# First score tile in plain fp32, with a new schedule for the first FFN's gathers, the layer-norm steps and the next batch's transposes

A Trainium2 kernel in raw Bass, reviewed for correctness before it was run.

## The reference

~~~python
import numpy as np
import jax
import jax.numpy as jnp
def _softmax(x, axis=-1):
    return jax.nn.softmax(x, axis=axis)
def _gelu(x):
    return jax.nn.gelu(x, approximate=True)
def _silu(x):
    return jax.nn.silu(x)
def _sigmoid(x):
    return jax.nn.sigmoid(x)
def _layernorm(x, axis=-1, eps=1e-05):
    m = jnp.mean(x, axis=axis, keepdims=True)
    v = jnp.var(x, axis=axis, keepdims=True)
    return (x - m) / jnp.sqrt(v + eps)
def _scatter_add(tgt, idx, src, axis=0):
    return tgt.at[idx].add(src)
def _segment_sum(src, seg, n):
    return jax.ops.segment_sum(src, seg, n)
kernel_name = 'mk_macaron_d1_jaxref_r8_7b21a2'
def setup_inputs(seed: int=0):
    np.random.seed(seed)
    _w = jnp.asarray
    def _L0_attn_setup():
        import jax, jax.numpy as jnp
        import numpy as np
        HIDDEN = 256
        N_HEADS = 16
        N_KV_HEADS = 4
        HEAD_DIM = 128
        THETA = 10000.0
        MASK_NEG = -2.3819763e+38
        def apply_rotary_emb(x, theta=THETA):
            B, S, H, D = x.shape
            half = D // 2
            freqs = 1.0 / theta ** (jnp.arange(0, D, 2, dtype=jnp.float32) / D)
            ang = jnp.arange(S, dtype=jnp.float32)[:, None] * freqs[None, :]
            cos = jnp.cos(ang)[None, :, None, :]
            sin = jnp.sin(ang)[None, :, None, :]
            xf = x.astype(jnp.float32)
            x1, x2 = (xf[..., :half], xf[..., half:])
            real = x1 * cos - x2 * sin
            imag = x1 * sin + x2 * cos
            return jnp.concatenate([real, imag], axis=-1).astype(x.dtype)
        key = jax.random.key(seed)
        k1, k2, k3 = jax.random.split(key, 3)
        B, S = (2, 256)
        lim_qkv = 1.0 / np.sqrt(HIDDEN)
        lim_o = 1.0 / np.sqrt(N_HEADS * HEAD_DIM)
        x = jax.random.normal(k1, (B, S, HIDDEN), dtype=jnp.float32)
        Wqkv = jax.random.uniform(k2, (HIDDEN, (N_HEADS + 2 * N_KV_HEADS) * HEAD_DIM), minval=-lim_qkv, maxval=lim_qkv, dtype=jnp.float32)
        Wo = jax.random.uniform(k3, (N_HEADS * HEAD_DIM, HIDDEN), minval=-lim_o, maxval=lim_o, dtype=jnp.float32)
        return {'x': x, 'Wqkv': Wqkv, 'Wo': Wo}
    _L0_attn_in = _L0_attn_setup()
    def _L0_ffn_setup():
        import jax, jax.numpy as jnp
        import numpy as np
        B, T, D, F, E, K = (2, 128, 256, 96, 16, 2)
        key = jax.random.key(seed)
        k0, k1, k2, k3, k4 = jax.random.split(key, 5)
        scale = 0.02
        return {'x': jax.random.normal(k0, (B, T, D), dtype=jnp.float32), 'router_w': jax.random.normal(k1, (D, E), dtype=jnp.float32) * scale, 'gate_w': jax.random.normal(k2, (E, D, F), dtype=jnp.float32) * scale, 'up_w': jax.random.normal(k3, (E, D, F), dtype=jnp.float32) * scale, 'down_w': jax.random.normal(k4, (E, F, D), dtype=jnp.float32) * scale}
    _L0_ffn_in = _L0_ffn_setup()
    _d = {'L0_attn_x': _L0_attn_in['x'], 'L0_attn_Wqkv': _L0_attn_in['Wqkv'], 'L0_attn_Wo': _L0_attn_in['Wo'], 'L0_ffn_router_w': _L0_ffn_in['router_w'], 'L0_ffn_gate_w': _L0_ffn_in['gate_w'], 'L0_ffn_up_w': _L0_ffn_in['up_w'], 'L0_ffn_down_w': _L0_ffn_in['down_w']}
    _x0 = _d['L0_attn_x']
    _d['L0_attn_x'] = jax.random.normal(jax.random.fold_in(jax.random.key(seed), 1), (4, 512, 256), dtype=_x0.dtype)
    del _x0
    return _d
def reference(L0_attn_x, L0_attn_Wqkv, L0_attn_Wo, L0_ffn_router_w, L0_ffn_gate_w, L0_ffn_up_w, L0_ffn_down_w):
    def _L0_attn_ref(x, Wqkv, Wo):
        import jax, jax.numpy as jnp
        import numpy as np
        HIDDEN = 256
        N_HEADS = 16
        N_KV_HEADS = 4
        HEAD_DIM = 128
        THETA = 10000.0
        MASK_NEG = -2.3819763e+38
        def apply_rotary_emb(x, theta=THETA):
            B, S, H, D = x.shape
            half = D // 2
            freqs = 1.0 / theta ** (jnp.arange(0, D, 2, dtype=jnp.float32) / D)
            ang = jnp.arange(S, dtype=jnp.float32)[:, None] * freqs[None, :]
            cos = jnp.cos(ang)[None, :, None, :]
            sin = jnp.sin(ang)[None, :, None, :]
            xf = x.astype(jnp.float32)
            x1, x2 = (xf[..., :half], xf[..., half:])
            real = x1 * cos - x2 * sin
            imag = x1 * sin + x2 * cos
            return jnp.concatenate([real, imag], axis=-1).astype(x.dtype)
        B, S, _ = x.shape
        q_size = N_HEADS * HEAD_DIM
        kv_size = N_KV_HEADS * HEAD_DIM
        g = N_HEADS // N_KV_HEADS
        xqkv = x @ Wqkv
        xq = xqkv[..., :q_size].reshape(B, S, N_HEADS, HEAD_DIM)
        xk = xqkv[..., q_size:q_size + kv_size].reshape(B, S, N_KV_HEADS, HEAD_DIM)
        xv = xqkv[..., q_size + kv_size:].reshape(B, S, N_KV_HEADS, HEAD_DIM)
        xq = apply_rotary_emb(xq)
        xk = apply_rotary_emb(xk)
        xk = jnp.repeat(xk, g, axis=2)
        xv = jnp.repeat(xv, g, axis=2)
        scale = HEAD_DIM ** (-0.5)
        scores = jnp.einsum('bqhd,bkhd->bhqk', xq, xk) * scale
        causal_add = jnp.triu(jnp.full((S, S), MASK_NEG, dtype=jnp.float32), k=1)
        scores = scores + causal_add[None, None]
        probs = jax.nn.softmax(scores, axis=-1)
        attn = jnp.einsum('bhqk,bkhd->bqhd', probs, xv).reshape(B, S, q_size)
        return attn @ Wo
    def _L0_ffn_ref(x, router_w, gate_w, up_w, down_w):
        import jax, jax.numpy as jnp
        import numpy as np
        B, T, D, F, E, K = (2, 128, 256, 96, 16, 2)
        scores = jnp.einsum('btd,de->bte', x, router_w).astype(jnp.float32)
        probs = jax.nn.softmax(scores, axis=-1)
        routing_weights, routing_idx = jax.lax.top_k(probs, K)
        routing_weights = routing_weights / jnp.sum(routing_weights, axis=-1, keepdims=True)
        routing_weights = routing_weights.astype(x.dtype)
        one_hot = jax.nn.one_hot(routing_idx, E, dtype=x.dtype)
        combine = jnp.einsum('btk,btke->bte', routing_weights, one_hot)
        g = jnp.einsum('btd,edf->ebtf', x, gate_w)
        u = jnp.einsum('btd,edf->ebtf', x, up_w)
        h = jax.nn.silu(g) * u
        expert_out = jnp.einsum('ebtf,efd->ebtd', h, down_w)
        out = jnp.einsum('ebtd,bte->btd', expert_out, combine)
        return out
    x = L0_attn_x
    x = x + 0.5 * _L0_ffn_ref(_layernorm(x, axis=-1), L0_ffn_router_w, L0_ffn_gate_w, L0_ffn_up_w, L0_ffn_down_w)
    x = x + _L0_attn_ref(_layernorm(x, axis=-1), L0_attn_Wqkv, L0_attn_Wo)
    x = x + 0.5 * _L0_ffn_ref(_layernorm(x, axis=-1), L0_ffn_router_w, L0_ffn_gate_w, L0_ffn_up_w, L0_ffn_down_w)
    return x
_drawn_inputs = setup_inputs
def setup_inputs(seed=0):
    import zlib
    import numpy as np
    out = dict(_drawn_inputs(seed))
    spreads = {}
    factors = {'L0_ffn_router_w': 8.0,
     'L0_ffn_gate_w': 7.789,
     'L0_ffn_up_w': 7.719,
     'L0_ffn_down_w': 7.69}
    for name, (base, spread) in spreads.items():
        noise = np.random.default_rng([zlib.crc32(name.encode()), seed]).standard_normal(out[name].shape)
        drawn = base * np.exp(spread * noise) if base else spread * noise
        out[name] = jnp.asarray(drawn.astype(out[name].dtype))
    for name, factor in factors.items():
        out[name] = (out[name] * factor).astype(out[name].dtype)
    return out
~~~

## The kernel before

This version passed the check below.

Parts that the change does not touch are left out, as marked.

~~~python
from contextlib import ExitStack
import concourse.bass as bass
import numpy as np
from concourse import mybir
F32 = mybir.dt.float32
F32R = mybir.dt.float32r
BF16 = mybir.dt.bfloat16
I32 = mybir.dt.int32
ALU = mybir.AluOpType
ACT = mybir.ActivationFunctionType
AX_X = mybir.AxisListType.X
P = 128
EPS = 1e-5
class Pool:
    def __init__(self, z, p, n, b0, b1, tiles, halves):
        self.p, self.n, self.b0, self.b1, self.tiles, self.halves = p, n, b0, b1, tiles, halves
        self.nt = (b1 - b0) * z.T
        self.t0 = b0 * z.T
        self.nh = self.nt // 2
        self.tokens = n * z.N + self.t0
        self.ns = z.E - 1 + -(-(2 * self.nt * P - (z.E - 1)) // P)
        self.end = tiles + self.ns
# ... lines 23 to 39 left out
def program(nc, A, z, ctx):
    B, S, D, E, F, T, K, G, KV, N = z.B, z.S, z.D, z.E, z.F, z.T, z.K, z.G, z.KV, z.N
# ... lines 42 to 46 left out
    MT = max(q.nt for q in pools)
    NFIRST = pools[1].end
    def sb(name, shape, dt, at=ctx):
        return at.enter_context(nc.sbuf_tensor("sb_" + name, shape, dt))
    def sem(name):
        return ctx.enter_context(nc.semaphore(name))
# ... lines 53 to 75 left out
    RW = D + 1
    with ExitStack() as own:
        sb("wF_below", [P, 40, 512], F32, own)
        lxC = sb("lxC", [P, 1, 512], F32, own)
        C = routing(own, "C")
# ... lines 81 to 97 left out
    with ExitStack() as own:
# ... lines 99 to 101 left out
        O = routing(own, "O")
# ... lines 103 to 112 left out
    ps = ctx.enter_context(nc.psum_tensor("ps", [P, 8, 512], F32))
    xs = [nc.dram_tensor(f"xs{n}", (pools[n].ns * P, RW), F32) for n in range(2)]
    xs += [xs[1], xs[0]]
    ys = [nc.dram_tensor(f"ys{q.p}", (q.ns * P, D), F32) for q in pools]
    RING, XR, FR, GR = 8, 10, 4, 16
# ... lines 118 to 188 left out
    UB = KV * T
    PB = KV * T * (T + 1) // 2
    SBANK, TBANK, OBANK, WBANK, JBANK = 0, 3, 5, 6, 7
# ... lines 192 to 196 left out
    def bank_before(m):
        M = UB * G
        return next(d for d in range(1, 9) if bank_of((m - d) % M) == bank_of(m % M))
    KCOL, VCOL, VALUES = G, G + 1, G + 2
    LAST_GROUP = UB - T
    LN_GROUP = KV - 2
    ORDER = {
# ... lines 204 to 214 left out
        pt_lo,-2,2 x_add2,-3,0 max,0,0 recip,-1,0 max,0,1 pt_lo,-1,0 x_add,-3,1 a_lo,-2,0 x_add2,-3,1 pt_lo,-1,1
        Jd,0,4 max,0,2 max,0,3 pt_lo,-1,2 x_add,-2,0 max,1,0 x_add2,-2,0 pt_lo,-1,3 recip,0,0 max,1,1 Jd,0,0
        x_add,-2,1 x_add2,-2,1 max,1,2 a_lo,-1,0 pt_lo,0,0 max,1,3 max,2,0 Jd,0,1 x_add,-1,0 recip,1,0
        x_add2,-1,0 max,2,1 max,2,2 pt_lo,1,0 x_add,-1,1 a_lo,0,0 x_add2,-1,1 Jd,0,2 max,2,3 pt_lo,1,1 x_add,0,0
        x_add2,0,0 max,3,0 recip,2,0 Jd,0,3 x_add,0,1 x_add2,0,1 max,3,1 pt_lo,2,0 a_lo,1,0 max,3,2 pt_lo,2,1
        max,3,3 Jd,0,6 x_add,1,0""",
        "pool": """
        PM,0,4 PL,0,4 PM,0,0 PL,0,0 PM,0,1 PL,0,1 PM,0,2 PL,0,2 PM,0,3 PL,0,3""",
    }
    ORDER_LAST = {
# ... lines 225 to 229 left out
        "act": """
        pt_hi,-1,0 exp,0,0 exp,0,1 a_hi,-2,0 pt_hi,-1,1 pt_hi,-1,2 exp,0,2 exp,0,3 pt_hi,-1,3 exp,1,0 pt_hi,0,0
        exp,1,1 a_hi,-1,0 exp,1,2 exp,1,3 exp,2,0 a_hi,0,0 pt_hi,1,0 pt_hi,1,1 exp,2,1 exp,2,2 exp,2,3 a_hi,1,0
        exp,3,0 pt_hi,2,0 exp,3,1 pt_hi,2,1 exp,3,2 pt_hi,2,2 exp,3,3 pt_hi,3,0 a_hi,2,0 pt_hi,3,1 pt_hi,3,2
        pt_hi,3,3 a_hi,3,0""",
        "dve": """
        pt_lo,-2,2 x_add2,-3,0 max,0,0 recip,-1,0 max,0,1 pt_lo,-1,0 x_add,-3,1 a_lo,-2,0 x_add2,-3,1 pt_lo,-1,1
        max,0,2 pt_lo,-1,2 max,0,3 x_add,-2,0 max,1,0 x_add2,-2,0 recip,0,0 pt_lo,-1,3 x_add,-2,1 max,1,1
        x_add2,-2,1 pt_lo,0,0 max,1,2 a_lo,-1,0 max,1,3 max,2,0 x_add,-1,0 recip,1,0 x_add2,-1,0 a_lo,0,0
        pt_lo,1,0 x_add,-1,1 max,2,1 x_add2,-1,1 max,2,2 pt_lo,1,1 max,2,3 x_add,0,0 max,3,0 x_add2,0,0
        recip,2,0 max,3,1 a_lo,1,0 x_add,0,1 pt_lo,2,0 x_add2,0,1 pt_lo,2,1 max,3,2 max,3,3 x_add,1,0 x_add2,1,0
        pt_lo,2,2 recip,3,0 x_add,1,1 x_add2,1,1 pt_lo,3,0 a_lo,2,0 pt_lo,3,1 pt_lo,3,2 x_add,2,0 x_add2,2,0
        pt_lo,3,3 x_add,2,1 x_add2,2,1 a_lo,3,0 x_add,3,0 x_add2,3,0 x_add,3,1 x_add2,3,1""",
        "pool": "",
    }
    def group_order(engine, g, table=None):
        out, due = [], carried.get((engine, g - 1), [])
        for item in (table or ORDER)[engine].split():
            what, unit, n = item.split(",")
            k, n = int(unit) + g * T, int(n)
            out.append((what, k, n))
            due = [(wait - 1, w) for wait, w in due]
            if what == "recip" and 0 <= k - LN_FROM < LN_STEPS:
                out.append(("ln", k, k - LN_FROM))
            if g == LN_GROUP and what in ("J", "Ja", "Jd") and n == VALUES:
                due = [(after, (what, k, -1 - kk)) for kk, after in enumerate(AX_AFTER[what])]
            out += [w for wait, w in due if wait == 0]
            due = [(wait, w) for wait, w in due if wait > 0]
        carried[engine, g] = due
        return out
    AX_AFTER = {"J": (2, 4), "Ja": (1, 3), "Jd": (1, 3)}
    LN_STEPS = 8
    LN_FROM = LAST_GROUP - 1 - LN_STEPS
    carried = {}
    order = [(k, n) for g in range(KV) for w, k, n in group_order("pe", g) if w == "J"]
    JN = len(order)
    JB = JN, (G + 1) * KV, JN - KV
    FIRST = [KCOL, *range(G), VCOL, VALUES]
    def task_count(k, col):
        more, k = divmod(k, UB)
        n = order.index((k, col))
        ropes = sum(0 <= c < VCOL for _, c in order[:n])
        dv = sum(c != VCOL for _, c in order[:n])
        return G + 3 + more * JB[0] + n, G + 1 + more * JB[1] + ropes, G + 2 + more * JB[2] + dv
    def first_counts(r):
        return [r, min(r, G + 1), min(r, G + 1)]
    def counts_of(b, k, col, counts):
        return counts or [JB[i] * b + v for i, v in enumerate(task_count(k, col))]
# ... lines 278 to 282 left out
    def bank_of_task(k, c):
        return JBANK if k >= 0 or c[0] % 2 == 0 else OBANK
    def rope_slot(col):
        return FIRST.index(col) % 2
    def slot_left(col):
        return 0 if col == KCOL else 1
    def projected(g):
        return G + 3 + JN * (B - 1) + sum(n >= 0 and k < g * T for k, n in order)
    PT_SLOT, A_SLOT, ODD, EVEN, XH = 0, 8, 12, 24, 36
    def set_base(g):
        return EVEN if g % 2 == 0 else ODD
    def q_at(g, h, part):
        return wF[:, set_base(g) + 2 * h + part]
    def k_at(g, part):
        return wF[:, set_base(g) + 2 * G + part]
    def v_at(g, part):
        return wF[:, set_base(g) + 2 * G + 2 + part]
    def pT_at(n, part):
        return wF[:, PT_SLOT + 2 * (n % 4) + part]
    def a_at(k, part):
        return wF[:, A_SLOT + 2 * (k % 2) + part]
    def xh_at(kk):
        return wF[:, XH + kk]
    def xl_at(kk):
        return wF[:, XH + K + kk]
    def qkv_w(g, col, k, part):
        at = (col % 2) * D + k * P
        return wA[:, 2 * (3 * g + col // 2) + part, at:at + P]
    def wo_w(g, h, part):
        hq = G * g + h
        at = (hq % 2) * D
        return wA[:, 2 * (z.UQ + hq // 2) + part, at:at + D]
    SCALE = float(P) ** -0.5
    HP = P // 2
    wF_flat = wF_raw[:].rearrange("p a c -> p (a c)")
    wA_flat = wA_raw[:].rearrange("p a c -> p (a c)")
    GU_AT, DN_AT = (0, 12 * 512), (12 * 512, EVEN * 512)
# ... lines 320 to 340 left out
    ROUTE = [O, O, C, O]
# ... lines 342 to 368 left out
    LOGBANKS = (2, 5, JBANK, 5)
# ... lines 370 to 391 left out
    GU_PARTS, DN_PARTS = 4, 2
    W_LANDED = 16 * (GU_PARTS + DN_PARTS)
    def zero_parts(n):
        cols, most = pools[n].ns * RW, (4 * 512, 512)[n]
        return [(at, min(most, cols - at)) for at in range(0, cols, most)]
    def head_of(engine):
        return [(w, k, n) for w, k, n in group_order(engine, 0) if k >= 0]
    def spread(items, extra, start=0.0, end=1.0):
        items = list(items)
        L = len(items)
        at = [int(L * (start + (end - start) * j / max(len(extra), 1))) for j in range(len(extra))]
        for j, (a, e) in enumerate(zip(at, extra)):
            items.insert(a + j, e)
        return items
    SPLIT_LATE = {"act": (0.3, 0.6), "dve": (0.5, 0.8)}
    GATHERS = {(0, 1): range(16, 20), (0, 2): range(20, 24), (0, 3): range(24, 28), (1, 1): range(28, 32)}
    def turn_of(engine, b):
        out = []
        for g in range(1, KV + 1):
            items = group_order(engine, g)
            if b < B - 1 and g == 1 and engine == "pool":
                items = items + [("power", 0, 3 + b)]
            if b == B - 2 and g == KV and engine == "pool":
                items = spread(items, [("power", 0, B + 2)], 0.35, 0.4)
            if (b, g) in GATHERS and engine == "pool":
                items = spread(items, [("gather", 0, j) for j in GATHERS[b, g]], 0.0, 1.0)
            if (b, g) == (0, 1) and engine in ("act", "dve"):
                items = spread(items, [("weights", 0, u) for u in range(LATE, z.UA)], *SPLIT_LATE[engine])
            if b == B - 2 and g == KV:
                items = third_pool(engine, g - KV, items)
            out += items
        return out
    SECOND = 3
    EARLY_ROWS = 7
    SHARES = {
        "pe": {},
        "act": {0: [(0.6, 0.8, range(7))], 1: [(0.0, 0.05, range(7, 8)), (0.7, 0.8, range(12, 16))]},
        "dve": {0: [(0.05, 0.15, range(8)), (0.15, 0.2, range(8, 10)), (0.5, 0.55, range(10, 12))],
                1: [(0.05, 0.15, range(18, 22)), (0.15, 0.2, range(22, 24)), (0.6, 0.65, range(24, 26))],
                2: [(0.72, 1.0, range(30, 37))], 3: [(0.06, 0.18, range(37, 41))]},
        "pool": {3: [(0.0, 0.0, range(12 + SECOND))]},
    }
    AFTER = {
# ... lines 435 to 438 left out
        "dve": {1: {"max,1,1": 14, "max,2,0": 15, "x_add2,-1,1": 16, "x_add2,0,0": 17},
                2: {"max,1,1": 28, "max,2,0": 29}},
        "pool": {},
    }
    LOGIT_AFTER = [(1, -1, 3), (1, 0, 0), (1, 1, 0), (1, 1, 1), (2, -1, 3), (2, 0, 0)]
# ... lines 444 to 446 left out
    def third_tile(h):
        g, i, j = LOGIT_AFTER[h]
        return (B - 1) * PB + tiles_before(g * T + i) + j
    def third_pool(engine, g, items):
        due = [(int(len(items) * (start + (end - start) * j / len(steps))), n)
               for start, end, steps in SHARES[engine].get(g, []) for j, n in enumerate(steps)]
# ... lines 453 to 459 left out
        return out + [("third", 0, step) for place, step in due if place >= len(items)]
    def tail_of(engine):
        out = []
        for g in range(1, KV):
# ... lines 464 to 487 left out
    LOAD_FROM, SPLIT_FROM, LATE = 1, 9, z.UA - 2
# ... lines 489 to 502 left out
    ADD_FROM = 7
    def gathered(j):
        return wF_flat[:, (j % GR) * D:(j % GR + 1) * D]
    NORMS = [O["rs"][:, :, pools[p].t0:pools[p].t0 + pools[p].nt] for p in (0, 1)] + [rs[:]] * B
    NORMS += [C["rs"][:, :, 0:2 * T], C["rs"][:, :, 2 * T:MT], O["rs"][:, :, 0:T]]
    NORMS = list(enumerate(NORMS))
    chain = {"n": 0, "norms": 0}
    block = ctx.enter_context(nc.Block())
    def gate_up_weights(engine, n):
        width = E * z.GU // GU_PARTS
        for i in range(GU_PARTS):
            engine.dma_start((wF_flat, wA_flat)[n][:, GU_AT[n] + i * width:GU_AT[n] + (i + 1) * width],
                             A["wgu"][:, i * width:(i + 1) * width]).then_inc(w_in[n], 16)
    def down_weights(engine, n):
        width = E * D // DN_PARTS
        for i in range(DN_PARTS):
# ... lines 519 to 521 left out
    def _(sp):
# ... lines 523 to 526 left out
        def zero_tiles(n):
            rows = xs[n][:].rearrange("(p r) d -> p (r d)", p=P)
            for at, width in zero_parts(n):
                sp.dma_start(rows[:, at:at + width], zeros(width)).then_inc(zero_out[n], 16)
        def load_tile(q, s):
            at = q.tiles + s
# ... lines 533 to 537 left out
        def store_tile(q, s):
            at = q.tiles + s
            sp.wait_ge(y_evac, at + 1)
            sp.dma_start(ys[q.p][s * P:(s + 1) * P, :], yo(at)).then_inc(y_out[at % RING], 16)
        def tiles(first, second):
            loads = [(first, s) for s in range(first.ns)] + [(second, s) for s in range(second.ns)]
            out = 0
# ... lines 545 to 574 left out
        rank_constants(pools[2])
        sp.wait_ge(proj_done, projected(KV - 1))
        gate_up_weights(sp, 1)
        sp.wait_ge(pv_done, (B - 1) * PB + tiles_before(LAST_GROUP))
        down_weights(sp, 1)
        sp.wait_ge(wo_done, (G // 2) * ((B - 1) * UB + 2 * T))
# ... lines 581 to 589 left out
    def _(act):
# ... lines 591 to 595 left out
        def weights(u):
            hi, rest, raw = unit(u)
            act.wait_ge(raw_in[u], 16)
            nc.scalar.activation(hi, raw, ACT.Copy).then_inc(w_hi, 1)
        def normalise(q, j):
            act.wait_ge(ln_done, 1 if q.p < 2 else 2 if j < 2 * T else 3)
# ... lines 602 to 608 left out
        def lx_copy(q, h):
            at = q.halves + h
            act.wait_ge(lt_done, at + 1)
            if at >= 2:
                act.wait_ge(logit_done, at if q.p == 2 else at - 1)
            nc.scalar.activation(lx(q, h), ps[:, lx_bank(q, h)], ACT.Copy).then_inc(lx_done, 1)
        def gap_exp(q):
            act.wait_ge(gap_done, q.p + 1)
            nc.scalar.activation(gap(q, 1), gap(q, 0), ACT.Exp).then_inc(gexp_done, 1)
        def xt_copy(s):
            act.wait_ge(xt_ps, s + 1)
            nc.scalar.activation(xT[:, s % 2], x_at(s), ACT.Copy).then_inc(xt_done, 1)
        def silu(s):
            act.wait_ge(gu_done, s + 1)
            nc.scalar.activation(sg[:, s % 2], gu_ps(s)[:, 0:F], ACT.Silu).then_inc(silu_done, 1)
        def h_copy(s):
            act.wait_ge(ht_ps, s + 1)
            if s >= 2:
                act.wait_ge(y_ps, s - 1)
            nc.scalar.activation(hT[0:F, s % 2], h_at(s), ACT.Copy).then_inc(ht_done, 1)
        def first_head(i):
            if i in (23, 24):
                kk = i - 23
                act.wait_ge(a0T_done, 1)
                nc.scalar.activation(xh_at(kk), ps[:, A0BANKS[kk]], ACT.Copy).then_inc(ax_hi, 1)
            r, odd = divmod(i - 28, 2)
            if odd == 0 and 0 <= r <= G:
# ... lines 636 to 661 left out
        def ax_part(b, kk, n):
            act.wait_ge(proj_done, n + 1)
            nc.scalar.activation(xh_at(kk), ps[:, JBANK], ACT.Copy).then_inc(proj_act, 1)
        def task(b, k, col, counts=None):
            c = counts_of(b, k, col, counts)
            bank = bank_of_task(k, c)
# ... lines 668 to 671 left out
            if col == VCOL:
                act.wait_ge(rope_sum, c[1] - slot_left(col))
                nc.scalar.activation(ropeB[:, rope_slot(col)], ps[:, bank], ACT.Copy).then_inc(proj_act, 1)
                return
            if col == VALUES:
                if k >= 0:
                    act.wait_ge(pv_done, b * PB + max(tiles_before(g * T - T), 1))
                nc.scalar.activation(v_at(g, 0), ps[:, bank], ACT.Copy).then_inc(proj_act, 1)
                return
            r = c[1]
            if r >= 2:
                act.wait_ge(rope_sum, r - slot_left(col))
            act.wait_ge(proj_dve, c[2] + 1)
            scale = 1.0 if col == KCOL else SCALE
            slot = rope_slot(col)
            nc.scalar.activation(ropeB[0:HP, slot], ps[HP:P, bank], ACT.Copy, scale=scale)
            nc.scalar.activation(ropeB[HP:P, slot], ps[0:HP, bank], ACT.Copy, scale=scale).then_inc(proj_act, 1)
        def rope_hi(b, k, col, counts=None):
            c = counts_of(b, k, col, counts)
            g = k // T + 1
            act.wait_ge(rope_sum, c[1] + 1)
            if k >= 0:
                act.wait_ge(s_done, b * UB * G + max((g - 1) * T * G, 1))
            dst = k_at(g, 0) if col == KCOL else q_at(g, col, 0)
            nc.scalar.activation(dst, xf[:, rope_slot(col)], ACT.Copy).then_inc(q_hi, 1)
        def exp(b, k, h):
            i = k % T
            m = b * UB * G + k * G + h
            act.wait_ge(nmax_done, m + 1)
            if not (b == 0 and k < 2):
                act.wait_ge(pt_done, b * PB + tiles_before(k - 1))
            nc.scalar.activation(prob[k % 2][:, h, 0:(i + 1) * P], ps[:, bank_of((k * G + h) % (UB * G)), 0:(i + 1) * P],
                                 ACT.Exp, bias=nmax[:, k % 2, h:h + 1], accum_out=ssum[:, k % 2, h:h + 1]).then_inc(exp_done, 1)
        def pt_his(b, k, j):
            n = b * PB + tiles_before(k) + j
            act.wait_ge(pt_done, n + 1)
            if not (b == 0 and tiles_before(k) + j < 4):
                act.wait_ge(pv_done, b * PB + max(tiles_before(k) + j - 3, 1))
            nc.scalar.activation(pT_at(tiles_before(k) + j, 0), ps[:, TBANK + (tiles_before(k) + j) % 2], ACT.Copy)\
              .then_inc(pt_hi, 1)
        def a_his(b, k):
            act.wait_ge(pv_done, b * PB + tiles_before(k + 1))
            if not (b == 0 and k < 2):
                act.wait_ge(wo_done, (G // 2) * (b * UB + k - 1))
            nc.scalar.activation(a_at(k, 0), ps[:, OBANK], ACT.Copy).then_inc(a_hi, 1)
        def do(b, items):
            for what, k, n in items:
                if what == "exp":
                    exp(b, k, n)
                elif what == "pt_hi":
                    pt_his(b, k, n)
                elif what == "a_hi":
                    a_his(b, k)
                elif what == "Ja":
                    task(b, k, n)
                elif what == "rope_hi":
# ... lines 728 to 760 left out
    def _(dve):
        def link(ins):
            ins.then_inc(stat_step, 1)
            chain["n"] += 1
            dve.wait_ge(stat_step, chain["n"])
        def step(ins):
            ins.then_inc(stat_step, 1)
            chain["n"] += 1
# ... lines 769 to 803 left out
        def rsqrt_end(m, q):
            nc.vector.scalar_tensor_tensor(m[:, 4], m[:, 0], -1.0, q[:, 1], ALU.mult, ALU.mult).then_inc(ln_done, 1)
        def rows(q, first, last):
            r = ROUTE[q.p]
            if q.p == 3:
                dve.wait_ge(wo_done, (G // 2) * B * UB)
            for j in range(first, last):
                t = q.t0 + j
                nc.vector.tensor_scalar(row(q, j), x[:, t // T, t % T], r["mv"][:, 0, j:j + 1], r["rs"][:, 1, j:j + 1],
                                        ALU.subtract, ALU.mult).then_inc(xn_done[q.p], 1)
        def lcopy(q, h):
            halves = 1 if q.p == 2 else q.nh
# ... lines 816 to 827 left out
        def pick_out(q, k):
            link(nc.vector.tensor_tensor(plane(q, 2 + k), plane(q, 1), over_e(q, per_token(q, "lm", 2)), ALU.is_ge))
        def route(q, part):
            if part == 0:
                dve.wait_ge(lcopy_done, copies(q, q.nh - 1))
# ... lines 833 to 847 left out
            else:
# ... lines 849 to 853 left out
                nc.vector.tensor_tensor_scan(onehot(q, 1), resets(q), onehot(q, 0), 0.0, ALU.mult, ALU.add)\
                  .then_inc(onehot_done, 1)
        def places(q, part):
            r = ROUTE[q.p]
            te, end, base = r["ex"][:, 0], r["ex"][:, 1], r["ex"][:, 2]
# ... lines 859 to 877 left out
            else:
                nc.vector.tensor_copy(pos[:, :, q.t0:q.t0 + q.nt], r["pf"][:, :, 0:q.nt]).then_inc(pos_done, 1)
                link(nc.vector.tensor_scalar(r["ex"][:, 3], end, slot_index(q), None, ALU.is_le))
                link(nc.vector.tensor_reduce(r["cnt"][:], r["ex"][:, 3], AX_X, ALU.add))
                nc.vector.tensor_scalar(tab[:, q.p:q.p + 1], r["cnt"][:], float(E - 1), None, ALU.min).then_inc(tab_done, 1)
        def shares(q):
            dve.wait_ge(gexp_done, q.p + 1)
# ... lines 885 to 891 left out
        def weights_low(u):
            hi, rest, raw = unit(u)
            dve.wait_ge(w_hi, u + 1)
            nc.vector.tensor_tensor(rest, raw, hi.bitcast(F32), ALU.subtract).then_inc(w_lo, 1)
        def h(s):
            dve.wait_ge(silu_done, s + 1)
            nc.vector.tensor_tensor(sg[:, s % 2], sg[:, s % 2], gu_ps(s)[:, F:2 * F], ALU.mult).then_inc(h_done, 1)
        def evacuate(q, s):
            dve.wait_ge(y_ps, s + 1)
            if s >= RING:
                dve.wait_ge(y_out[s % RING], stored(s - RING))
            nc.vector.tensor_scalar(yo(s), y_at(s), tile_at(q, s)[:, D:D + 1], None, ALU.mult).then_inc(y_evac, 1)
        def first_norm(i):
            if 10 <= i < 10 + T:
# ... lines 906 to 976 left out
        def third(n):
# ... lines 978 to 1004 left out
            else:
                rsqrt_end(m, s)
        def task(b, k, col, counts=None):
            c = counts_of(b, k, col, counts)
            g = k // T + 1
            bank = bank_of_task(k, c)
            if col < 0:
                dve.wait_ge(proj_act, c[0] + 1)
                nc.vector.tensor_tensor(xl_at(-1 - col), ps[:, bank], xh_at(-1 - col).bitcast(F32), ALU.subtract)\
                  .then_inc(proj_dve, 1)
                return
            if col == VALUES:
                dve.wait_ge(proj_act, c[0] + 1)
                nc.vector.tensor_tensor(v_at(g, 1), ps[:, bank], v_at(g, 0).bitcast(F32), ALU.subtract).then_inc(proj_dve, 1)
                return
            dve.wait_ge(proj_done, c[0] + 1)
            r = c[1]
            if r >= 2:
                dve.wait_ge(q_lo, r - slot_left(col))
            nc.vector.scalar_tensor_tensor(xf[:, rope_slot(col)], ps[:, bank], 1.0 if col == KCOL else SCALE, cos[:],
                                           ALU.mult, ALU.mult).then_inc(proj_dve, 1)
        def rope_lo(r):
            dve.wait_ge(q_hi, r + 1)
            hi, lo = (k_at(0, q) if FIRST[r] == KCOL else q_at(0, FIRST[r], q) for q in (0, 1))
            nc.vector.tensor_tensor(lo, xf[:, r % 2], hi.bitcast(F32), ALU.subtract).then_inc(q_lo, 1)
        def maximum(b, k, h):
            i = k % T
            m = b * UB * G + k * G + h
            dve.wait_ge(s_done, m + 1)
            if not (b == 0 and k < 2):
                dve.wait_ge(exp_done, m - 2 * G + 1)
            nc.vector.tensor_reduce(nmax[:, k % 2, h:h + 1], ps[:, bank_of((k * G + h) % (UB * G)), 0:(i + 1) * P],
                                    AX_X, ALU.max, negate=True).then_inc(nmax_done, 1)
        def pt_los(b, k, j):
            n = b * PB + tiles_before(k) + j
            dve.wait_ge(pt_hi, n + 1)
            nc.vector.tensor_tensor(pT_at(tiles_before(k) + j, 1), ps[:, TBANK + (tiles_before(k) + j) % 2],
                                    pT_at(tiles_before(k) + j, 0).bitcast(F32), ALU.subtract).then_inc(pt_lo, 1)
        def reciprocal_sum(b, k):
            dve.wait_ge(exp_done, b * UB * G + (k + 1) * G)
# ... lines 1045 to 1047 left out
        def a_los(b, k):
            dve.wait_ge(a_hi, b * UB + k + 1)
            nc.vector.tensor_tensor(a_at(k, 1), ps[:, OBANK], a_at(k, 0).bitcast(F32), ALU.subtract).then_inc(a_lo, 1)
        def x_add(b, k, h):
            dve.wait_ge(wo_done, (G // 2) * (b * UB + k) + h // 2 + 1)
# ... lines 1053 to 1057 left out
            nc.vector.scalar_tensor_tensor(x[:, b, k_own % T], ps[:, WBANK, at:at + D], rinv[:, k % 4, h:h + 1],
                                           x[:, b, k_own % T], ALU.mult, ALU.add).then_inc(xadd_done, 1)
        def do(b, items):
            for what, k, n in items:
                if what == "max":
# ... lines 1063 to 1126 left out
    def _(pool):
        def power(n, r):
            pool.wait_ge(var_done, n + 1)
            nc.gpsimd.tensor_tensor(r[:, 1], r[:, 0], exponent[:, 0:r.shape[2]], ALU.pow).then_inc(power_done, 1)
        def place_of(q, k, t):
            return bass.IndirectOffsetOnAxis(ap=pos[:, k, q.t0 + t:q.t0 + t + 1], axis=0)
        def scatter(q, n):
            at = q.tokens + n
            if n == 0:
                pool.wait_ge(weight_done, q.p + 1)
                pool.wait_ge(pos_done, q.p + 1)
                if q.n == 0:
                    pool.wait_ge(zero_out[q.p], 16 * len(zero_parts(q.p)))
                else:
                    pool.wait_ge(xt_ps, NFIRST)
                pool.wait_ge(xn_done[q.p], q.nt)
            if n < q.nt:
                nc.gpsimd.indirect_dma_start(out=xs[q.p][:], out_offset=place_of(q, 0, n), in_=rows_of(q)[:, n],
                                             in_offset=None).then_inc(first_in[at % FR], 16)
            if n >= SECOND:
                t, was = n - SECOND, at - SECOND
                pool.wait_ge(first_in[was % FR], 16 * (was // FR + 1))
                nc.gpsimd.tensor_copy(rows_of(q)[:, t, D:D + 1], wgt[:, q.t0 + t:q.t0 + t + 1]).then_inc(second_set, 1)
                pool.wait_ge(second_set, was + 1)
                nc.gpsimd.indirect_dma_start(out=xs[q.p][:], out_offset=place_of(q, 1, t), in_=rows_of(q)[:, t],
                                             in_offset=None).then_inc(scattered[q.p], 16)
        def gather(n, j):
            t, k = pair(j)
            q = next(q for q in pools if q.n == n and j in gathers_of(q))
            if j == gathers_of(q)[0]:
                for r in range(RING):
                    pool.wait_ge(y_out[r], stored(last_in(r, q.end)))
            where = bass.IndirectOffsetOnAxis(ap=pos[:, k, t:t + 1], axis=0)
            if n == 1:
                if j >= GR:
                    pool.wait_ge(gadd_done, j - GR + 1)
                nc.gpsimd.indirect_dma_start(out=gathered(j), out_offset=None, in_=ys[q.p][:],
                                             in_offset=where).then_inc(gat_in[j % GR], 16)
                return
            if k == 1:
                pool.wait_ge(acc_in[t], accumulated(0))
            nc.gpsimd.indirect_dma_start(out=x[:, t // T, t % T], out_offset=None, in_=ys[q.p][:], in_offset=where,
                                         compute_op=ALU.add).then_inc(acc_in[t], 16)
        def rope(b, k, col, counts=None):
            if col < 0 or col == VCOL:
                return
            c = counts_of(b, k, col, counts)
            pool.wait_ge(proj_act, c[0] + 1)
            slot = rope_slot(col)
            nc.gpsimd.tensor_tensor(ropeB[:, slot], ropeB[:, slot], sin[:], ALU.mult).then_inc(rope_mul, 1)
            pool.wait_ge(rope_mul, c[1] + 1)
            pool.wait_ge(proj_dve, c[2] + 1)
            nc.gpsimd.tensor_tensor(xf[:, slot], xf[:, slot], ropeB[:, slot], ALU.add).then_inc(rope_sum, 1)
        def rope_lo(b, k, col, counts=None):
            c = counts_of(b, k, col, counts)
            g = k // T + 1
            pool.wait_ge(q_hi, c[1] + 1)
            hi, lo = (k_at(g, q) if col == KCOL else q_at(g, col, q) for q in (0, 1))
            nc.gpsimd.tensor_tensor(lo, xf[:, rope_slot(col)], hi.bitcast(F32), ALU.subtract).then_inc(q_lo, 1)
        def do(b, items):
            for what, k, n in items:
                if what == "PM":
                    rope(b, k, n)
                elif what == "PL":
                    rope_lo(b, k, n)
                elif what == "gather":
                    gather(0, n)
                elif what == "power":
                    power(*NORMS[n])
                elif what == "third":
                    scatter(pools[2], n)
        nc.gpsimd.memset(exponent[:], -0.5).then_inc(exponent_set, 1)
        pool.wait_ge(exponent_set, 1)
        power(*NORMS[0])
        power(*NORMS[1])
        for q in pools[0:2]:
            for n in range(q.nt + SECOND):
                scatter(q, n)
        for j in gathers_of(pools[0]):
            gather(0, j)
        power(*NORMS[2])
        pool.wait_ge(tab_in, 32)
        for r in range(G + 1):
            rope(0, -1, FIRST[r], counts=first_counts(r))
        do(0, spread(head_of("pool"), [("gather", 0, j) for j in range(2 * T, 4 * T)], 0.0, 0.7))
        for b in range(B - 1):
            do(b, turn_of("pool", b))
        do(B - 1, tail_of("pool"))
        power(*NORMS[B + 4])
        for n in range(pools[3].nt + SECOND):
            scatter(pools[3], n)
        for q in pools[2:4]:
            for j in gathers_of(q):
                gather(1, j)
    @block.tensor
    def _(pe):
        def mm(out, lhsT, rhs, start, stop):
            return nc.tensor.matmul(out, lhsT, rhs, start=start, stop=stop)
        projections = {"act": 0, "dve": 0, "logits": 0}
        def projection_bank():
# ... lines 1227 to 1254 left out
        def ranks(q):
# ... lines 1256 to 1260 left out
            R = ranks_at(q)
            mm(R, upper(q), onehot(q, 0), True, False)
            by_tile = onehot(q, 1).rearrange("p (e t) -> p e t", e=E)
            mm(R.rearrange("p (e t) -> p e t", e=E)[:, :, 1:q.nt], ones(q), by_tile[:, :, 0:q.nt - 1], False, True)
            mm(counts_at(q), ones(q), by_tile[:, :, q.nt - 1], True, True).then_inc(rank_done, 1)
        def expert_of(q, s):
            return nc.values_load(tab[s:s + 1, q.p:q.p + 1], engines=[mybir.EngineType.PE], min_val=0, max_val=E - 1,
# ... lines 1268 to 1282 left out
        def down(q, s, e):
            pe.wait_ge(ht_done, s + 1)
            if s >= 1:
                pe.wait_ge(y_evac, s)
            mm(y_at(s), hT[0:F, s % 2], dn_w(q.n, e * D, D), True, True).then_inc(y_ps, 1)
        def beside(q, i):
            if q.p == 1 and i == 22:
# ... lines 1290 to 1335 left out
        def ax_transposes(b, kk, c):
# ... lines 1337 to 1341 left out
            ins.then_inc(proj_done, 1)
        def task(b, k, col, counts=None):
            c = counts_of(b, k, col, counts)
            projections["act"], projections["dve"] = c[0] + 1, c[2] + (col != VCOL)
# ... lines 1346 to 1348 left out
            bank = bank_of_task(k, c)
            g = (k // T + 1) % KV
            if col == VALUES:
                pe.wait_ge(proj_act, c[0])
                for t in range(T):
                    ins = nc.tensor.transpose(ps[:, bank, t * P:(t + 1) * P], ropeB[:, rope_slot(VCOL), t * P:(t + 1) * P],
                                              ident[:])
            else:
                o = ps[:, bank]
                for kk in range(K):
                    mm(o, qkv_w(g, col, kk, 0), xh_at(kk), kk == 0, False)
                    mm(o, qkv_w(g, col, kk, 1), xh_at(kk), False, False)
                    ins = mm(o, qkv_w(g, col, kk, 0), xl_at(kk), False, kk == K - 1)
            ins.then_inc(proj_done, 1)
        def scores_of(b, k, h):
            g, i = divmod(k, T)
            m = k * G + h
            if not (b == 0 and m < 3):
                pe.wait_ge(exp_done, b * UB * G + m - bank_before(m) + 1)
            elif m == 0:
                pe.wait_ge(mask_in, 32)
            if h == 0 and i == 0:
                pe.wait_ge(q_lo, (G + 1) * (KV * b + g) + 1)
            if i == 0:
                pe.wait_ge(q_lo, (G + 1) * (KV * b + g) + 2 + h)
            o = ps[:, bank_of(m % (UB * G)), 0:(i + 1) * P]
            rows = slice(i * P, (i + 1) * P)
            mm(o, q_at(g, h, 0)[:, rows], k_at(g, 0)[:, 0:(i + 1) * P], True, False)
            mm(o, q_at(g, h, 0)[:, rows], k_at(g, 1)[:, 0:(i + 1) * P], False, False)
            mm(o, q_at(g, h, 1)[:, rows], k_at(g, 0)[:, 0:(i + 1) * P], False, False)
            mm(o[:, rows], identb[:], causal[:], False, True).then_inc(s_done, 1)
        def prob_transposes(b, k, j):
            tb = tiles_before(k) + j
            if not (b == 0 and tb < 2):
                pe.wait_ge(pt_lo, b * PB + tb - 1)
            if projections["logits"]:
                pe.wait_ge(lcopy_done, projections["logits"])
            for h in range(G):
                if j == 0:
                    pe.wait_ge(exp_done, b * UB * G + k * G + h + 1)
                ins = nc.tensor.transpose(ps[:, TBANK + tb % 2, h * P:(h + 1) * P], prob[k % 2][:, h, j * P:(j + 1) * P],
                                          ident[:])
            ins.then_inc(pt_done, 1)
        def values_of(b, k, j):
            g, i = divmod(k, T)
            tb = tiles_before(k) + j
            pe.wait_ge(pt_lo, b * PB + tb + 1)
            if j == 0:
                if not (b == 0 and k == 0):
                    pe.wait_ge(a_lo, b * UB + k)
                if i == 0:
                    pe.wait_ge(proj_dve, JB[2] * b + values_use(g))
            keys = slice(j * P, (j + 1) * P)
            o = ps[:, OBANK]
            mm(o, v_at(g, 0)[:, keys], pT_at(tb, 0), j == 0, False)
            mm(o, v_at(g, 1)[:, keys], pT_at(tb, 0), False, False)
            mm(o, v_at(g, 0)[:, keys], pT_at(tb, 1), False, j == i).then_inc(pv_done, 1)
        def project(b, k, half):
            g = (k // T) % KV
# ... lines 1408 to 1418 left out
            ins.then_inc(wo_done, 1)
        def do(b, items):
            for what, k, n in items:
                if what == "S":
# ... lines 1423 to 1461 left out
def layouts(L0_attn_x, L0_attn_Wqkv, L0_attn_Wo, L0_ffn_router_w, L0_ffn_gate_w, L0_ffn_up_w, L0_ffn_down_w):
# ... lines 1463 to 1467 left out
    B, S, D, T, K, H, KV, G, E, F, N = z.B, z.S, z.D, z.T, z.K, z.H, z.KV, z.G, z.E, z.F, z.N
# ... lines 1469 to 1479 left out
    falling = np.tile(np.arange(E, 0, -1, dtype=f), (P, 1))
# ... lines 1481 to 1494 left out
def kernel(**inputs):
# ... lines 1496 to 1500 left out
    dram = {name[3:]: nc.dram_tensor(name, a.shape, mybir.dt.from_np(a.dtype), kind="ExternalInput").ap()
            for name, a in arrays.items()}
    dram["out"] = nc.dram_tensor("out_y", (z.B, P, z.T, z.D), F32, kind="ExternalOutput").ap()
# ... lines 1504 to 1507 left out
~~~

## The change

The diagonal score tile (query tile 0 against key tile 0) is computed with one fp32 matmul instead of three split fp32r products. Its fp32 operands sit in the first 128 columns of each query slot, and in the low-part columns of head 0 that are no longer needed. The tile can then start once ScalarE has copied q and k, and the low parts are needed only from tile 1 on. The first batch's gathers, layer-norm steps and reciprocal-root are also moved later, and the transposes of the next batch are spread further apart, to take work off the critical path.

~~~diff
--- before.py
+++ after.py
@@ -241,26 +241,26 @@
         pt_lo,2,2 recip,3,0 x_add,1,1 x_add2,1,1 pt_lo,3,0 a_lo,2,0 pt_lo,3,1 pt_lo,3,2 x_add,2,0 x_add2,2,0
         pt_lo,3,3 x_add,2,1 x_add2,2,1 a_lo,3,0 x_add,3,0 x_add2,3,0 x_add,3,1 x_add2,3,1""",
         "pool": "",
     }
-    def group_order(engine, g, table=None):
+    def group_order(engine, g, table=None, first=False):
         out, due = [], carried.get((engine, g - 1), [])
         for item in (table or ORDER)[engine].split():
             what, unit, n = item.split(",")
             k, n = int(unit) + g * T, int(n)
             out.append((what, k, n))
             due = [(wait - 1, w) for wait, w in due]
-            if what == "recip" and 0 <= k - LN_FROM < LN_STEPS:
-                out.append(("ln", k, k - LN_FROM))
+            if what == "recip":
+                out += [("ln", k, step) for step in (LN_FIRST if first else LN_AT).get(k, ())]
             if g == LN_GROUP and what in ("J", "Ja", "Jd") and n == VALUES:
                 due = [(after, (what, k, -1 - kk)) for kk, after in enumerate(AX_AFTER[what])]
             out += [w for wait, w in due if wait == 0]
             due = [(wait, w) for wait, w in due if wait > 0]
         carried[engine, g] = due
         return out
-    AX_AFTER = {"J": (2, 4), "Ja": (1, 3), "Jd": (1, 3)}
-    LN_STEPS = 8
-    LN_FROM = LAST_GROUP - 1 - LN_STEPS
+    AX_AFTER = {"J": (3, 7), "Ja": (2, 5), "Jd": (2, 6)}
+    LN_AT = {3: (0,), 4: (1,), 5: (2,), 6: (3,), 8: (5,), 9: (6,), 10: (7,)}
+    LN_FIRST = {5: (0,), 6: (1,), 7: (2, 3), 9: (5, 6), 10: (7,)}
     carried = {}
     order = [(k, n) for g in range(KV) for w, k, n in group_order("pe", g) if w == "J"]
     JN = len(order)
     JB = JN, (G + 1) * KV, JN - KV
@@ -294,8 +294,12 @@
     def q_at(g, h, part):
         return wF[:, set_base(g) + 2 * h + part]
     def k_at(g, part):
         return wF[:, set_base(g) + 2 * G + part]
+    def first_q(g, h):
+        return wF_raw[:, set_base(g) + 2 * h, 0:P]
+    def first_k(g):
+        return wF_raw[:, set_base(g) + 1, 0:P]
     def v_at(g, part):
         return wF[:, set_base(g) + 2 * G + 2 + part]
     def pT_at(n, part):
         return wF[:, PT_SLOT + 2 * (n % 4) + part]
@@ -403,19 +407,21 @@
         for j, (a, e) in enumerate(zip(at, extra)):
             items.insert(a + j, e)
         return items
     SPLIT_LATE = {"act": (0.3, 0.6), "dve": (0.5, 0.8)}
-    GATHERS = {(0, 1): range(16, 20), (0, 2): range(20, 24), (0, 3): range(24, 28), (1, 1): range(28, 32)}
+    GATHERS = {(0, 1): range(12, 16), (0, 2): range(16, 20), (0, 3): range(20, 26), (1, 1): range(26, 32)}
     def turn_of(engine, b):
         out = []
         for g in range(1, KV + 1):
-            items = group_order(engine, g)
-            if b < B - 1 and g == 1 and engine == "pool":
+            items = group_order(engine, g, first=b == 0)
+            if b == 0 and g == 2 and engine == "pool":
+                items = spread(items, [("power", 0, 3)], 0.2, 0.3)
+            elif b < B - 1 and g == 1 and engine == "pool":
                 items = items + [("power", 0, 3 + b)]
             if b == B - 2 and g == KV and engine == "pool":
                 items = spread(items, [("power", 0, B + 2)], 0.35, 0.4)
             if (b, g) in GATHERS and engine == "pool":
-                items = spread(items, [("gather", 0, j) for j in GATHERS[b, g]], 0.0, 1.0)
+                items = spread(items, [("gather", 0, j) for j in GATHERS[b, g]], 0.0, 0.5 if g == 1 else 1.0)
             if (b, g) == (0, 1) and engine in ("act", "dve"):
                 items = spread(items, [("weights", 0, u) for u in range(LATE, z.UA)], *SPLIT_LATE[engine])
             if b == B - 2 and g == KV:
                 items = third_pool(engine, g - KV, items)
@@ -691,10 +697,13 @@
             g = k // T + 1
             act.wait_ge(rope_sum, c[1] + 1)
             if k >= 0:
                 act.wait_ge(s_done, b * UB * G + max((g - 1) * T * G, 1))
-            dst = k_at(g, 0) if col == KCOL else q_at(g, col, 0)
-            nc.scalar.activation(dst, xf[:, rope_slot(col)], ACT.Copy).then_inc(q_hi, 1)
+            whole = xf[:, rope_slot(col)]
+            first, dst, part = (first_k(g), k_at(g, 0), slice(0, S)) if col == KCOL else \
+                               (first_q(g, col), q_at(g, col, 0), slice(P, S))
+            nc.scalar.activation(first, whole[:, 0:P], ACT.Copy)
+            nc.scalar.activation(dst[:, part], whole[:, part], ACT.Copy).then_inc(q_hi, 1)
         def exp(b, k, h):
             i = k % T
             m = b * UB * G + k * G + h
             act.wait_ge(nmax_done, m + 1)
@@ -1025,9 +1034,11 @@
                                            ALU.mult, ALU.mult).then_inc(proj_dve, 1)
         def rope_lo(r):
             dve.wait_ge(q_hi, r + 1)
             hi, lo = (k_at(0, q) if FIRST[r] == KCOL else q_at(0, FIRST[r], q) for q in (0, 1))
-            nc.vector.tensor_tensor(lo, xf[:, r % 2], hi.bitcast(F32), ALU.subtract).then_inc(q_lo, 1)
+            part = slice(0 if FIRST[r] == KCOL else P, S)
+            nc.vector.tensor_tensor(lo[:, part], xf[:, r % 2, part], hi[:, part].bitcast(F32), ALU.subtract)\
+              .then_inc(q_lo, 1)
         def maximum(b, k, h):
             i = k % T
             m = b * UB * G + k * G + h
             dve.wait_ge(s_done, m + 1)
@@ -1181,9 +1192,11 @@
             c = counts_of(b, k, col, counts)
             g = k // T + 1
             pool.wait_ge(q_hi, c[1] + 1)
             hi, lo = (k_at(g, q) if col == KCOL else q_at(g, col, q) for q in (0, 1))
-            nc.gpsimd.tensor_tensor(lo, xf[:, rope_slot(col)], hi.bitcast(F32), ALU.subtract).then_inc(q_lo, 1)
+            part = slice(0 if col == KCOL else P, S)
+            nc.gpsimd.tensor_tensor(lo[:, part], xf[:, rope_slot(col), part], hi[:, part].bitcast(F32), ALU.subtract)\
+              .then_inc(q_lo, 1)
         def do(b, items):
             for what, k, n in items:
                 if what == "PM":
                     rope(b, k, n)
@@ -1207,9 +1220,9 @@
         power(*NORMS[2])
         pool.wait_ge(tab_in, 32)
         for r in range(G + 1):
             rope(0, -1, FIRST[r], counts=first_counts(r))
-        do(0, spread(head_of("pool"), [("gather", 0, j) for j in range(2 * T, 4 * T)], 0.0, 0.7))
+        do(0, spread(head_of("pool"), [("gather", 0, j) for j in range(2 * T, 3 * T)], 0.0, 0.7))
         for b in range(B - 1):
             do(b, turn_of("pool", b))
         do(B - 1, tail_of("pool"))
         power(*NORMS[B + 4])
@@ -1366,17 +1379,18 @@
             if not (b == 0 and m < 3):
                 pe.wait_ge(exp_done, b * UB * G + m - bank_before(m) + 1)
             elif m == 0:
                 pe.wait_ge(mask_in, 32)
-            if h == 0 and i == 0:
-                pe.wait_ge(q_lo, (G + 1) * (KV * b + g) + 1)
-            if i == 0:
-                pe.wait_ge(q_lo, (G + 1) * (KV * b + g) + 2 + h)
+            if i < 2:
+                pe.wait_ge((q_hi, q_lo)[i], (G + 1) * (KV * b + g) + 2 + h)
             o = ps[:, bank_of(m % (UB * G)), 0:(i + 1) * P]
             rows = slice(i * P, (i + 1) * P)
-            mm(o, q_at(g, h, 0)[:, rows], k_at(g, 0)[:, 0:(i + 1) * P], True, False)
-            mm(o, q_at(g, h, 0)[:, rows], k_at(g, 1)[:, 0:(i + 1) * P], False, False)
-            mm(o, q_at(g, h, 1)[:, rows], k_at(g, 0)[:, 0:(i + 1) * P], False, False)
+            if i == 0:
+                mm(o, first_q(g, h), first_k(g), True, False)
+            else:
+                mm(o, q_at(g, h, 0)[:, rows], k_at(g, 0)[:, 0:(i + 1) * P], True, False)
+                mm(o, q_at(g, h, 0)[:, rows], k_at(g, 1)[:, 0:(i + 1) * P], False, False)
+                mm(o, q_at(g, h, 1)[:, rows], k_at(g, 0)[:, 0:(i + 1) * P], False, False)
             mm(o[:, rows], identb[:], causal[:], False, True).then_inc(s_done, 1)
         def prob_transposes(b, k, j):
             tb = tiles_before(k) + j
             if not (b == 0 and tb < 2):
~~~

## The check

The check is the build for the chip, then a run in the instruction-level simulator with its race detector on. The run must end, and the outputs must be finite and agree with the reference within bounds. The ways it can end:

A. it passes
B. a data race: two accesses to the same memory (SBUF, PSUM or DRAM) that nothing orders, a PSUM bank conflict among them
C. a semaphore race: a wait that different increments can meet, or an increment or clear that is not ordered with a wait and can change what the wait sees
D. deadlock or hang: instructions wait on each other for ever, whether the build finds the cycle, the simulator stops, or the run times out
E. NaN or inf turns up in an output or on the way
F. wrong values: finite, but they differ from the reference by more than the check allows
G. a read of memory that was never written or still holds another tile's data, or an access out of bounds
H. the build refuses the kernel: no space, an operand or instruction that the hardware rules do not allow, or a check of the builder such as low-precision accumulation
I. the chip stops the program with an error

## The review, before the run

**fp32 first tile: layout.** `first_q` overlays columns 0:128 of the hi slot. `first_k` is `set_base(g) + 1`, the lo slot of head 0, columns 0:128. Both `rope_lo` versions now write only `slice(P, S)` for queries, so nothing overwrites either. For i >= 1 the rows start at 128, so no fp32r read touches the fp32 bytes. K hi and lo remain whole.

**Ordering of these slots.** ScalarE issues two copies and only the second increments `q_hi`. The `ropeB` pair in `task` already relies on this in-order pattern. PE waits `q_hi >= 5*(4b+g)+2+h` for i = 0 and the same count of `q_lo` for i = 1. K is count 1 and head h is count 2+h, so both operands are covered. Reuse by group g+2 waits for `s_done` past all of group g. In group 1, slot 13 lies over the first FFN's down weights, but slot 12 was already written under the same `s_done >= 1`. Safe.

**`q_lo` with two producers.** VectorE makes counts 1 to 5 and GpSimd the rest. GpSimd's first one follows `proj_dve` of the K task, which VectorE issues after its own five. Safe.

**Gathers.** The ranges 8..12, 12..16, 16..20, 20..26 and 26..32 cover 8..32 once, in order. Batch 1's tiles are issued before `PM,0,1` of group 1, ahead of the normalisation that needs them.

**Layer-norm tables.** Step 4 is missing from both tables. `LN_AT` otherwise keeps the old places, so step 4 looks like an idle slot left for GpSimd's power. Its body is not shown.

**`AX_AFTER`.** On VectorE, kk0 lands after `pt_lo,-2,2` and kk1 after `max,0,1` of the next group, both before `Jd,0,4`. This needs PE to have `S,0,1` before `J,0,4`. That is likely but not visible.

**Power in `turn_of`: the least trusted place.** The new branch is `if b == 0 and g == 2 and engine == "pool"`, followed by `elif b < B - 1 and g == 1 and engine == "pool"`.
- At b = 0, g = 1 the first test is false and the second is true, so `("power", 0, 3)` is still appended to group 1.
- At b = 0, g = 2 the first branch inserts `("power", 0, 3)` again.
- `do` calls `power(*NORMS[n])` with no guard, so NORMS[3] runs twice.

The first call waits `var_done >= 4`. That should come from step 3, which `LN_FIRST` puts at unit 7, the fourth VectorE item of group 2. Nothing before that item needs group 2 work from GpSimd, so GpSimd stalls and then goes on. It increments `power_done` to 4.

GpSimd then runs gather 16, PM4, PL4, gather 17 and the second power. This writes `rs[:, 1]` again and raises `power_done` to 5. VectorE's steps 5 and 6 sit at unit 9. The first call has already met their wait for the fourth power. The nearest other link is `Jd,0,1`, whose `q_lo` wait reaches only PL4, which precedes the second power. So a GpSimd write and a VectorE read of `rs[:, 1]` have nothing between them. Equal values do not order the accesses.

The surplus carries into batch 1. The wait for a fifth power is already met when step 5 comes at unit 8, before `Jd,0,0`. `Jd,0,4` there needs only group 1's PL items, which precede the real power at the end of that list. Step 5 can then read batch 0's result, again unordered.

The forecast escapes only if step 7 alone reads `rs[:, 1]`, because `Jd,0,2` waits for PL0, which follows the second power. If `var_done` comes only at step 5, the group 1 power blocks PL4, `Jd,0,1` never passes, and the kernel deadlocks.

**Build and numerics.** Slices and dtypes agree, and an fp32 matmul of 128 by 128 is legal. Plain fp32 is no less accurate than the split.

Chances: A 0.09, B 0.74, C 0.03, D 0.08, E 0.01, F 0.03, G 0.01, H 0.01, I 0.00

Forecast: B

## The result

The version failed with a data race.

~~~text
RaceCondition: Single-core race (core 0)
READ(sb_rs) without proper synchronization with prior op WRITE(sb_rs) which is Pool instruction #120, but this READ is only synchronized with Pool instructions through #118.
Prior Instruction I-8231 :  PL TensorTensor wait:S[var_done]>=4 out=[dt.float32@sb_rs_set+4:[[16, 128], [1, 4]]] in=[dt.float32@sb_rs_set:[[16, 128], [1, 4]], dt.float32@sb_exponent_set:[[16, 128], [1, 4]]] op=AluOpType.pow  update:S[power_done]++1
Current Instruction I-4880 : DVE TensorTensor wait:S[power_done]>=4 out=[dt.float32@sb_rs_set+8:[[16, 128], [1, 4]]] in=[dt.float32@sb_rs_set+4:[[16, 128], [1, 4]], dt.float32@sb_rs_set+4:[[16, 128], [1, 4]]] op=AluOpType.mult  update:S[stat_step]++1
~~~

## The repair

A later version passed the same check. Against the failing version:

~~~diff
--- before.py
+++ after.py
@@ -409,19 +409,19 @@
         return items
     SPLIT_LATE = {"act": (0.3, 0.6), "dve": (0.5, 0.8)}
     GATHERS = {(0, 1): range(12, 16), (0, 2): range(16, 20), (0, 3): range(20, 26), (1, 1): range(26, 32)}
     def turn_of(engine, b):
         out = []
         for g in range(1, KV + 1):
             items = group_order(engine, g, first=b == 0)
             if b == 0 and g == 2 and engine == "pool":
                 items = spread(items, [("power", 0, 3)], 0.2, 0.3)
-            elif b < B - 1 and g == 1 and engine == "pool":
+            elif 0 < b < B - 1 and g == 1 and engine == "pool":
                 items = items + [("power", 0, 3 + b)]
             if b == B - 2 and g == KV and engine == "pool":
                 items = spread(items, [("power", 0, B + 2)], 0.35, 0.4)
             if (b, g) in GATHERS and engine == "pool":
                 items = spread(items, [("gather", 0, j) for j in GATHERS[b, g]], 0.0, 0.5 if g == 1 else 1.0)
             if (b, g) == (0, 1) and engine in ("act", "dve"):
                 items = spread(items, [("weights", 0, u) for u in range(LATE, z.UA)], *SPLIT_LATE[engine])
             if b == B - 2 and g == KV:
                 items = third_pool(engine, g - KV, items)
~~~

## Why

**The fault.** `turn_of` puts one power item into the GpSimd order twice. The new branch is `if b == 0 and g == 2 and engine == "pool":`, and the old one became `elif b < B - 1 and g == 1 and engine == "pool":`. The two tests name different groups, so `elif` does not make them exclusive over the loop. At b = 0, g = 1 the second appends `("power", 0, 3 + b)`, which is index 3. At b = 0, g = 2 the first inserts `("power", 0, 3)`. `do` runs `power(*NORMS[n])` each time, and nothing records that index 3 is done.

**Order of events.** The first call is the last item of group 1. It waits `var_done >= 4`, writes plane 1 of `rs`, and raises `power_done` from 3 to 4.

For group 2 the base list has ten items. `spread` at 0.2 puts the power at place 2, after `PM,0,4 PL,0,4`. Four gathers over eleven items have places 0, 2, 5 and 8, inserted at 0, 3, 7 and 11. GpSimd therefore runs gather 16, PM4, PL4, gather 17, then the second power. Its wait for `var_done` is already met, so it writes plane 1 again.

On VectorE, T is 4, so `recip,1,0` in group 2 is unit 9, where `LN_FIRST` puts steps 5 and 6. The reported reader multiplies `sb_rs_set+4` by itself into `sb_rs_set+8`, under `wait:S[power_done]>=4`. The first call meets that wait, so it does not cover the second.

The last earlier direct link from GpSimd is `Jd,0,1`. It is the third rope of its set, so its wait `dve.wait_ge(q_lo, r - slot_left(col))` reaches PL4 only. With gather 17 counted as one instruction, PL4 is #118, the gather #119 and the second power #120. That is the message: the read is "only synchronized with Pool instructions through #118", and the write is #120.

**The repair.** The single changed line is `elif 0 < b < B - 1 and g == 1 and engine == "pool":`. In batch 0 it leaves only the group 2 item; batches 1 and 2 still get indices 4 and 5. `power_done` then reaches 4 only through the one write of that result, so the existing wait orders the read after it.

This is a cure, because the extra writer is gone. It also removes the surplus count that would have lasted into later batches. There, a wait for five would have been met before the fifth result existed (worked from the code, not run).

Nothing else differs in the version that passed. The fp32 first tile, the `q_hi`/`q_lo` waits, the gather ranges, `AX_AFTER` and the two layer-norm tables stand as they were, so none of them alone caused this failure.

**Not settled.** The body of the layer-norm steps is left out. That the reader is step 5 rather than 6 is inferred from the tables and from how far the read was ordered. The instruction numbering is likewise a fit, not printed for each item.

## On a chip

Wrong values are possible, though no chip run is shown. The second write most likely puts the same values back, if plane 0 is unchanged, so the reported pair alone may do no harm; but the extra `power_done` increment could let batch 1 read the previous batch's result when GpSimd is late. This rests on the code, and on the Trainium skill's "Trainium Architecture — The Big Picture", which says engines run independently and unsynchronised access to shared memory is a real hazard.

## The review in hindsight

The review was right in both letter and cause. The deciding step was evaluating the two branches at b = 0 for g = 1 and g = 2: "At b = 0, g = 1 the first test is false and the second is true". From there it counted `power_done` to 4 and then 5, and laid out the group 2 list as "gather 16, PM4, PL4, gather 17 and the second power". It also found the last ordering link, "whose `q_lo` wait reaches only PL4". The tool's bounds of #118 and #120 fit that list.

It did not accept equal values as an excuse: "Equal values do not order the accesses." It also named what could overturn the forecast, namely that only step 7 reads plane 1, or that `var_done` comes at step 5. The recorded read, reached under `power_done>=4` and ordered only through #118, ruled out both. The `AX_AFTER` placement was left as "likely but not visible"; the later passing run kept those values.

## What to carry to other kernels

When a change moves a step to another trip of a loop, evaluate old and new conditions for every trip and count how often the step is emitted. `if`/`elif` excludes only within one trip. A duplicated producer is not harmless because it writes the same values: a consumer's counting wait is met by the first copy, so that wait does not order the second write with the read. List the other links between the two engines to see how far they really reach.
